# A change to a kernel

A Trainium2 kernel in raw Bass. Each change is traced through the code before it is run; then its result is given, and at the end why.

## The inputs

From the reference program:

~~~python
kernel_name = 'mk_dlrm_tower_d1_rec_r8_9c14e2'
~~~

The reference program's inputs, by name, type and shape:

~~~text
r_dense_t: float32 [2048, 256]
ids: int32 [2048, 26]
tbl_0: float32 [1250, 64]
tbl_1: float32 [1000, 64]
tbl_2: float32 [12500, 64]
tbl_3: float32 [1250, 64]
tbl_4: float32 [125000, 64]
tbl_5: float32 [125000, 64]
tbl_6: float32 [125000, 64]
tbl_7: float32 [1000, 64]
tbl_8: float32 [12500, 64]
tbl_9: float32 [1000, 64]
tbl_10: float32 [1250, 64]
tbl_11: float32 [1250, 64]
tbl_12: float32 [12500, 64]
tbl_13: float32 [12500, 64]
tbl_14: float32 [1250, 64]
tbl_15: float32 [12500, 64]
tbl_16: float32 [12500, 64]
tbl_17: float32 [1250, 64]
tbl_18: float32 [1250, 64]
tbl_19: float32 [1250, 64]
tbl_20: float32 [1250, 64]
tbl_21: float32 [1250, 64]
tbl_22: float32 [1250, 64]
tbl_23: float32 [1250, 64]
tbl_24: float32 [1000, 64]
tbl_25: float32 [12500, 64]
W_top1: float32 [768, 512]
b_top1: float32 [512]
W_top2: float32 [512, 256]
b_top2: float32 [256]
W_top3: float32 [256, 1]
L0_rec_Wd: float32 [128, 256]
L0_rec_gd: float32 [128]
L0_rec_bd: float32 [128]
L0_rec_Ws: float32 [128, 64]
L0_rec_gs: float32 [128]
L0_rec_bs: float32 [128]
L0_rec_Wsi: float32 [32, 26]
L0_rec_gsi: float32 [32]
L0_rec_bsi: float32 [32]
L0_rec_Wl: float32 [512, 528]
L0_rec_gl: float32 [512]
L0_rec_bl: float32 [512]
~~~

## The kernel

This version passes the check below. Parts that the changes do not touch are left out, as marked.

~~~python
from contextlib import ExitStack
import numpy as np
import concourse.bass as bass
from concourse import mybir
F32 = mybir.dt.float32
I32 = mybir.dt.int32
ALU = mybir.AluOpType
ACT = mybir.ActivationFunctionType
AX_X = mybir.AxisListType.X
P = 128
B = 2048
N_SP, D = 26, 64
D_DENSE = 256
E = 128
PROJ = 32
# ... lines 16 to 19 left out
TILE = 128
TILES = B // TILE
# ... lines 22 to 24 left out
BANK = 512
SPB = BANK // PROJ
MIX_BANKS = BLK // SPB
HALF = P // 2
SPH = SPB // 2
QUAD = 4
ONE, X, Y0 = 0, 1, 2
STEPS = 5
BLOCKS = 7
ITEMS = BLOCKS * STEPS
PAD = Y0 + PROJ
QUADS = TILE // QUAD
PLACES = [(0, 0), (33, 4), (65, 8), (97, 14), (115, 19), (89, 24), (61, 29)]
SUM_X_ROW, CONST_ROW = 32, 64
ZBANKS = 4
BANKS = MIX_BANKS
QUARTERS = BANKS * TILES
# ... lines 42 to 48 stand in the diff
    out, at = [], 0
    for c in range(CHUNKS):
        first, last = c * HALF // N_SP, (c * HALF + HALF - 1) // N_SP
        while first <= last:
            bank = first // SPH
            end = min(last + 1, (bank + 1) * SPH)
            out.append((c, first, end - first, bank, at))
            at += end - first
            first = end
    return out, at
def block_rows(k):
    return PLACES[k][0], PROJ - PLACES[k][1]
# ... lines 61 to 63 left out
def tower(nc, io):
    with ExitStack() as ctx:
        def sb(name, shape, dt=F32):
            return ctx.enter_context(nc.sbuf_tensor(name, shape, dt))
        def sem(name):
            return ctx.enter_context(nc.semaphore(name))
        bank_b, bank_c, bank_d = (
            ctx.enter_context(nc.psum_tensor(f"bank_{n}", [P, BANK], F32)) for n in "bcd")
        bank_aw = ctx.enter_context(nc.psum_tensor("bank_aw", [P, 2, BANK], F32))
        bank_z = ctx.enter_context(nc.psum_tensor("bank_z", [P, 3, BANK], F32))
        bank_a = bank_aw[:, 0, :]
        ident = sb("ident", [P, P])
        ones = sb("ones", [P, P])
        eps = sb("eps", [P, 1])
        ids_based = sb("ids_based", [P, (TILES + 1) * 2 * CHUNKS], I32)
# ... lines 79 to 84 left out
        wsi_b = sb("wsi_b", [P, WIN_COLS, PROJ])
        wsi_n = sb("wsi_n", [N_SP, PROJ])
        bs_row = sb("bs_row", [N_SP, E])
        y_bias = sb("y_bias", [P, PROJ])
        wl = sb("wl", [P, STEPS, MAXD])
        fold_w = sb("fold_w", [P, STEPS, 65])
        mask_a = sb("mask_a", [P, 64])
        mask_b = sb("mask_b", [P, STEPS, 64])
# ... lines 93 to 104 left out
        x_t = sb("x_t", [P, B])
        sum_x = sb("sum_x", [P, B])
# ... lines 107 to 110 left out
        row_std = sb("row_std", [P, 2 * CHUNKS])
        row_r = sb("row_r", [P, 2 * CHUNKS])
        mixed = sb("mixed", [P, 2, BANK])
        y = sb("y", [P, 2, 2, BANK])
# ... lines 115 to 120 stand in the diff
        l_sq = sb("l_sq", [P, MAXD])
        l_var = sb("l_var", [P, 1])
        l_std = sb("l_std", [P, 1])
# ... lines 124 to 129 left out
        x_var = sb("x_var", [P, TILES])
        x_std = sb("x_std", [P, TILES])
        x_r = sb("x_r", [P, TILES])
# ... lines 133 to 144 left out
        sum_x_kept = sem("sum_x_kept")
# ... lines 146 to 159 left out
        y_var_done = sem("y_var_done")
        y_std_done = sem("y_std_done")
        y_r_done = sem("y_r_done")
        r_ready = sem("r_ready")
        x_placed = sem("x_placed")
        z_done = sem("z_done")
        zs_kept = sem("zs_kept")
        z_moved = sem("z_moved")
        z_moved_last = sem("z_moved_last")
        z_out = sem("z_out")
# ... lines 170 to 176 left out
        z_kept = sem("z_kept")
        h1_done, h1_kept, h2_done, h2_kept, out_done, out_kept = (
            sem(n) for n in ("h1_done", "h1_kept", "h2_done", "h2_kept", "out_done", "out_kept"))
        stored = sem("stored")
        bank_y = [bank_b, bank_c]
        bank_m = bank_a
        bank_t = bank_g = bank_z[:, 0, :]
        bank_i = bank_z[:, 1, :]
        y_r = bank_i[:, ZQUADS * ITEMS:ZQUADS * ITEMS + 2 * SPB]
        bank_w = bank_aw[:, 1, :]
# ... lines 187 to 196 stand in the diff
            row, n = block_rows(k)
            lowest = PLACES[k][1]
            engine.dma_start(zd[row:row + n, :, :].rearrange("r (j g) i -> r j (g i)", j=QUAD),
                             zx[:, lowest:PROJ, k, :, :].rearrange("j p g i -> p j (g i)")).then_inc(moved, 16)
        block = ctx.enter_context(nc.Block())
        @block.vector
        def _(dve):
            count = [0]
            def step(ins, name=None):
                count[0] += 1
                ins.then_inc(prep, 1)
# ... lines 208 to 212 left out
            def add_row_base(first, end):
                v.tensor_tensor(ids_all[:, 2 * CHUNKS * first:2 * CHUNKS * end].rearrange("p (t n) -> p t n", t=end - first),
                                ids_all[:, 2 * CHUNKS * first:2 * CHUNKS * end].rearrange("p (t n) -> p t n", t=end - first),
                                row_base.rearrange("p (o n) -> p o n", o=1).broadcast_to([P, end - first, 2 * CHUNKS]),
# ... lines 217 to 219 left out
            add_row_base(1, TILES)
            step(v.memset(eps[:], EPS))
            step(v.memset(ones[:], 1.0), "constants")
            dve.wait_ge(s_small, 16 * 7)
            step(v.tensor_reduce(means[:, 0:1], ws_t[:], AX_X, ALU.add))
            step(v.tensor_scalar(means[:, 0:1], means[:, 0:1], -1.0 / E, None, ALU.mult))
            step(v.tensor_scalar(ws_t[:], ws_t[:], means[:, 0:1], None, ALU.add), "ws_centred")
            step(v.memset(gram[:], 0.0))
            step(v.tensor_tensor(gs_row[:], ws_t[:], gs_row[:], ALU.mult))
# ... lines 229 to 288 left out
            def linear_means():
                dve.wait_ge(wl_scaled, STEPS - 1)
                step(v.tensor_scalar(means[:, 0:STEPS], means[:, 0:STEPS], -1.0 / MAXD, None, ALU.mult), "wl_means")
            def square_form(k):
                t, q = divmod(k, BANKS)
                dve.wait_ge(gram_done, k + 1)
                if t:
                    dve.wait_ge(mix_done, min(k - 2, BANKS * t))
                a, b = GROUPS[q][0], GROUPS[q][-1] + 1
                v.tensor_tensor(scaled[:, a:b, :], bank_g[:, 0:(b - a) * P].rearrange("p (c n) -> p c n", n=P),
                                rows[t % 2][:, a:b, :], ALU.mult).then_inc(quad_done, 1)
            def row_mean_square(k):
                t, q = divmod(k, BANKS)
                dve.wait_ge(quad_done, k + 1)
                if t:
                    dve.wait_ge(row_std_done, k - 3)
                a, b = GROUPS[q][0], GROUPS[q][-1] + 1
                v.tensor_reduce(row_var[:, 2 * a:2 * b], scaled[:, a:b, :].rearrange("p c (a d) -> p (c a) d", d=D),
                                AX_X, ALU.add).then_inc(var_done, 1)
            def row_reciprocal(k):
                t, q = divmod(k, BANKS)
                dve.wait_ge(row_std_done, k + 1)
                if t:
                    dve.wait_ge(rows_scaled, k - 3)
                a, b = GROUPS[q][0], GROUPS[q][-1] + 1
                v.reciprocal(row_r[:, 2 * a:2 * b], row_std[:, 2 * a:2 * b]).then_inc(rstd_done, 1)
            def scale_rows(k):
                t, q = divmod(k, BANKS)
                dve.wait_ge(rstd_done, k + 1)
                dve.wait_ge(var_done, k + 1)
                a, b = GROUPS[q][0], GROUPS[q][-1] + 1
                v.tensor_tensor(scaled[:, a:b, :].rearrange("p c (a d) -> p (c a) d", d=D),
                                rows[t % 2][:, a:b, :].rearrange("p c (a d) -> p (c a) d", d=D),
                                row_r[:, 2 * a:2 * b].rearrange("p (n o) -> p n o", o=1)
                                .broadcast_to([P, 2 * (b - a), D]), ALU.mult).then_inc(rows_scaled, 1)
            def keep_y(k, blk):
                dve.wait_ge(y_done, 2 * k + blk + 1)
                if k >= 2:
                    dve.wait_ge(y_squared, 2 * (k - 2) + blk + 1)
                    dve.wait_ge(r_ready, k - 1)
                v.tensor_tensor(
                    y[:, k % 2, blk, :].rearrange("e (s p) -> e s p", p=PROJ),
                    bank_y[blk][:].rearrange("e (s p) -> e s p", p=PROJ),
                    y_bias[:].rearrange("e (o p) -> e o p", o=1).broadcast_to([P, SPB, PROJ]),
                    ALU.add).then_inc(y_kept, 1)
            def y_mean_square(k):
                dve.wait_ge(y_squared, 2 * k + 2)
                if k >= BANKS:
                    dve.wait_ge(y_std_done, k - 3)
                v.tensor_reduce(y_var[:, k % BANKS, :], y_sq[:, k % 2, :, :].rearrange("e a (s p) -> e (a s) p", p=PROJ),
                                AX_X, ALU.add).then_inc(y_var_done, 1)
            def y_reciprocal(k):
                dve.wait_ge(y_std_done, k + 1)
                if k:
                    dve.wait_ge(zs_kept, k)
                    dve.wait_ge(r_ready, k)
                v.reciprocal(y_r, y_std[:, k % BANKS, :]).then_inc(y_r_done, 1)
            def y_scale(k, blk):
                q = k % BANKS
                dve.wait_ge(y_r_done, k + 1)
                if k >= BANKS:
                    dve.wait_ge(z_done, k - 3)
                quad = (2 * q + blk) * (SPB // QUAD)
                ins = v.tensor_tensor(
                    r_vec[:, quad:quad + SPB // QUAD, :, Y0:PAD],
                    y[:, k % 2, blk, :].rearrange("e (g s p) -> e g s p", g=SPB // QUAD, p=PROJ),
                    y_r[:, blk * SPB:(blk + 1) * SPB].rearrange("e (g s o) -> e g s o", s=QUAD, o=1)
# ... lines 356 to 372 stand in the diff
                    dve.wait_ge(z_scaled, t)
                v.reciprocal(l_r[:], l_std[:]).then_inc(l_r_done, 1)
            scale_x(0)
            scale_x(1)
            square_form(0)
            row_mean_square(0)
            row_reciprocal(0)
# ... lines 380 to 405 stand in the diff
                if w == 1:
                    finish_x(2)
                    fold_weights()
                if w == 2:
                    finish_x(3)
                if w == 3:
                    last_step_weights()
# ... lines 413 to 425 stand in the diff
        def _(sp):
            sp.dma_start(ids_based[:], io["ids_based"]).then_inc(s_ids, 16)
            for dst, src in ((ws_t, "ws_t"), (gs_row, "gs_row"), (ident, "ident"), (cols, "cols"),
                             (wd_t, "wd_t"), (wsi_n, "wsi_n"), (bs_row, "bs_row")):
                sp.dma_start(dst[:], io[src]).then_inc(s_small, 16)
            sp.dma_start(dense_t[:], io["dense_t"], max_dma_last_dim=PIECE).then_inc(s_dense, 16)
            sp.dma_start(wsi_b[:], io["wsi_b"], max_dma_last_dim=PIECE).then_inc(s_wsi, 16)
            for dst, src in ((wl, "wl"), (mask_a, "mask_a"), (mask_b, "mask_b")):
                sp.dma_start(dst[:], io[src], max_dma_last_dim=PIECE).then_inc(s_wl, 16)
            for dst, src in ((w1, "w1"), (w2, "w2"), (w3, "w3")):
# ... lines 436 to 445 stand in the diff
                for k in range(BLOCKS):
                    move_in(sp, k, z_moved)
            sp.wait_ge(z_moved, Z_MOVES * (TILES - 1))
            for first, end in ((0, 3 * ZQUADS), (3 * ZQUADS, QUADS)):
# ... lines 450 to 456 stand in the diff
            for first, end in ((0, TILES - 1), (TILES - 1, TILES)):
                sp.wait_ge(out_kept, end)
                sp.dma_start(io["out"].rearrange("b o -> o b")[:, first * TILE:end * TILE],
                             out_row[:, first * TILE:end * TILE]).then_inc(stored, 16)
            sp.wait_ge(stored, 32)
        @block.gpsimd
        def _(pool):
            def gather(k):
                t, q = divmod(k, BANKS)
# ... lines 466 to 469 left out
                if t >= 2:
                    pool.wait_ge(rows_scaled, k - 2 * BANKS + 1)
                for c in GROUPS[q]:
                    for blk in range(2):
                        n = t * 2 * CHUNKS + 2 * c + blk
                        nc.gpsimd.indirect_dma_start(
                            rows[t % 2][:, c, D * blk:D * (blk + 1)], None, io["table"],
# ... lines 477 to 483 stand in the diff
        @block.tensor
        def _(pe):
            pe.wait_ge(s_small, 16 * 7)
# ... lines 487 to 489 left out
            pe.matmul(bank_b[:, 0:P], ws_e[:], ws_e[:], start=True, stop=True).then_inc(pe_prep, 1)
            pe.wait_ge(prep, prep_at["wsi_n"])
            pe.matmul(bank_c[:, 0:PROJ], bs_row[:], wsi_n[:], start=True, stop=True).then_inc(pe_prep, 1)
            pe.wait_ge(s_dense, 16)
            pe.wait_ge(prep, prep_at["y_bias"])
            def dense_product(j):
                for n in range(4):
                    first = (4 * j + n) * TILE
                    for i in range(2):
                        mm = pe.matmul(bank_four[j][:, n * E:(n + 1) * E], dense_t[:, i, first:first + TILE], wd_t[:, i, :],
                                       start=(i == 0), stop=(i == 1))
                mm.then_inc(pe_prep, 1)
            def turn_x(j):
# ... lines 503 to 505 left out
                for n in range(4):
                    mm = pe.transpose(bank_d[:, n * TILE:(n + 1) * TILE], x_row[j % 2][:, n, :], ident[:])
                mm.then_inc(pe_prep, 1)
            def fold():
                pe.wait_ge(prep, prep_at["fold_w"])
                for t in range(STEPS):
                    mm = pe.matmul(bank_l[0:65, :], fold_w[:, t, :], wl[:, t, :], start=(t == 0), stop=(t == STEPS - 1))
                mm.then_inc(fold_done, 1)
            def add_up_x(j):
                if j:
# ... lines 516 to 522 stand in the diff
                pe.wait_ge(gathered[t % 2][q], (t // 2 + 1) * (32 * len(GROUPS[q])))
                if k:
                    pe.wait_ge(quad_done, k)
                for n, c in enumerate(GROUPS[q]):
                    mm = pe.transpose(bank_t[:, n * P:(n + 1) * P], rows[t % 2][:, c, :], ident[:])
                mm.then_inc(turned, 1)
            def gram_product(k):
                pe.wait_ge(turned_kept, k + 1)
                for n, c in enumerate(GROUPS[k % BANKS]):
                    mm = pe.matmul(bank_g[:, n * P:(n + 1) * P], rows_t[:, c, :], gram[:], start=True, stop=True)
                mm.then_inc(gram_done, 1)
            def mix(k):
                q = k % BANKS
                if k == 0:
                    pe.wait_ge(prep, prep_at["wsi_b"])
                pe.wait_ge(rows_scaled, k + 1)
                if k:
                    pe.wait_ge(mix_kept, k)
                wins = [w for w in WINDOWS if w[3] == q]
                for n, (c, s0, num, _, w0) in enumerate(wins):
                    o = (s0 - q * SPH) * PROJ
                    for h in range(2):
                        half = slice(HALF * h, HALF * (h + 1))
                        mm = pe.matmul(bank_m2[:, h, o:o + num * PROJ], scaled[half, c, :], wsi_b[half, w0:w0 + num, :],
                                       start=(n == 0), stop=(n == len(wins) - 1), skip_group_check=True)
                mm.then_inc(mix_done, 1)
            def project(k):
                pe.wait_ge(mix_kept, k + 1)
                for blk in range(2):
                    half = slice(D * blk, D * (blk + 1))
                    if k:
                        pe.wait_ge(y_kept, 2 * (k - 1) + blk + 1)
                    else:
                        pe.wait_ge(prep, prep_at[f"x_row{blk}"])
                    pe.matmul(bank_y[blk][:], gs_row[half, :], mixed[half, k % 2, :], start=True, stop=True)\
                        .then_inc(y_done, 1)
            def interact(k):
                t, q = divmod(k, BANKS)
                if q == 0:
                    pe.wait_ge(x_placed, t + 1)
                if k:
                    pe.wait_ge(zs_kept, k)
                else:
                    pe.wait_ge(prep, prep_at["x_row3"])
                pe.wait_ge(r_ready, k + 1)
                for n in range(ZQUADS):
                    for s in range(QUAD):
                        own = r_vec[:, ZQUADS * q + n, s, :]
                        mm = pe.matmul(bank_i[PROJ * s:PROJ * (s + 1), n * ITEMS:(n + 1) * ITEMS],
                                       own[:, Y0:PAD], own, start=True, stop=True)
                mm.then_inc(z_done, 1)
            def linear(t, steps):
                if steps[0] == 0:
                    if t < TILES - 1:
                        pe.wait_ge(z_moved, Z_MOVES * (t + 1))
                    else:
# ... lines 579 to 588 stand in the diff
                    mm = pe.matmul(bank_lin[t], zd[:, :, s], wl[:, s, :], start=(s == 0), stop=(s == STEPS - 1))
                if steps[-1] == STEPS - 1:
                    mm.then_inc(l_done, 1)
            def turn_z(t):
                pe.wait_ge(z_scaled, t + 1)
                for c in range(3):
                    mm = pe.transpose(bank_lin[t][:, c * P:(c + 1) * P], z_row[:, c * P:(c + 1) * P], ident[:])
                mm.then_inc(z_turned, 1)
# ... lines 597 to 607 stand in the diff
                    for i in range(2):
                        pe.matmul(bank_h1[t][:, k * TILE:(k + 1) * TILE], w1[:, 3 + i, k * P:(k + 1) * P],
                                  dense_t[:, i, t * TILE:(t + 1) * TILE], start=(k + i == 0), stop=False,
                                  skip_group_check=True)
            def first_layer(t, parts):
                if parts[0] == 0:
                    pe.wait_ge(z_kept, t + 1)
                for k in parts:
                    for c in range(3):
                        mm = pe.matmul(bank_h1[t][:, k * TILE:(k + 1) * TILE], w1[:, c, k * P:(k + 1) * P], z_t[:, c, :],
                                       start=False, stop=(c == 2), skip_group_check=True)
# ... lines 619 to 628 stand in the diff
                        mm = pe.matmul(bank_h2[t][:, k * TILE:(k + 1) * TILE], w2[:, c, k * P:(k + 1) * P], h1[:, c, :],
                                       start=(c + k == 0), stop=(c == 3), skip_group_check=True)
# ... lines 631 to 636 stand in the diff
                        pe.wait_ge(h2_kept, 2 * t + c + 1)
                    mm = pe.matmul(bank_o[t][0:1, 0:TILE], w3[:, c:c + 1], h2[:, c, :], start=(c == 0), stop=(c == 1))
                mm.then_inc(out_done, 1)
# ... lines 640 to 656 stand in the diff
                mix(w)
# ... lines 658 to 690 stand in the diff
                third_layer(last)
            dense_product(0)
            dense_product(1)
# ... lines 694 to 698 left out
            for w in range(TAIL):
                old = w >= 1
                turn(w + 1)
                mix(w)
                gram_product(w + 1)
# ... lines 704 to 713 stand in the diff
            end()
        @block.scalar
        def _(act):
            act.wait_ge(prep, prep_at["constants"])
            nc.scalar.activation(warm[:], eps[:], ACT.Sqrt)
            def x_root(j):
                act.wait_ge(pe_prep, 4 + j)
                for n in range(4):
                    t = 4 * j + n
                    ins = nc.scalar.activation(y_sq[:, j // 2, j % 2, n * E:(n + 1) * E], bank_four[j][:, n * E:(n + 1) * E],
                                               ACT.Square, accum_out=x_var[:, t:t + 1])
                ins.then_inc(x_squared, 1)
                act.wait_ge(x_squared, j + 1)
                nc.scalar.activation(x_std[:, 4 * j:4 * j + 4], x_var[:, 4 * j:4 * j + 4], ACT.Sqrt, bias=eps[:],
# ... lines 728 to 734 stand in the diff
                for t in steps:
                    nc.scalar.activation(wl[:, t, :], wl[:, t, :], ACT.Copy, scale=col["gsi_q"][:, t:t + 1],
                                         accum_out=means[:, t:t + 1]).then_inc(wl_scaled, 1)
            def centre_linear(steps):
                act.wait_ge(prep, prep_at["wl_means"])
                act.wait_ge(wl_scaled, STEPS - 1)
                for t in steps:
                    nc.scalar.activation(wl[:, t, :], wl[:, t, :], ACT.Identity, bias=means[:, t:t + 1])\
                        .then_inc(wl_centred, 1)
            def square(k, blk):
                act.wait_ge(y_kept, 2 * k + blk + 1)
                if k >= 2:
                    act.wait_ge(y_var_done, k - 1)
                nc.scalar.activation(y_sq[:, k % 2, blk, :], y[:, k % 2, blk, :], ACT.Square).then_inc(y_squared, 1)
            def y_root(k):
                act.wait_ge(y_var_done, k + 1)
                if k >= BANKS:
# ... lines 752 to 759 stand in the diff
                                     scale=1.0 / PROJ).then_inc(y_std_done, 1)
            def keep_turned(k):
                act.wait_ge(turned, k + 1)
                if k >= BANKS:
                    act.wait_ge(gram_done, k - 3)
                cs = GROUPS[k % BANKS]
                nc.scalar.copy(rows_t[:, cs[0]:cs[-1] + 1, :],
                               bank_t[:, 0:len(cs) * P].rearrange("p (c n) -> p c n", n=P)).then_inc(turned_kept, 1)
            def row_root(k):
                act.wait_ge(var_done, k + 1)
                if k >= BANKS:
                    act.wait_ge(rstd_done, k - 3)
                a, b = GROUPS[k % BANKS][0], GROUPS[k % BANKS][-1] + 1
                nc.scalar.activation(row_std[:, 2 * a:2 * b], row_var[:, 2 * a:2 * b], ACT.Sqrt, bias=eps[:])\
                    .then_inc(row_std_done, 1)
            def keep_mixed(k):
                act.wait_ge(mix_done, k + 1)
                if k >= 2:
                    act.wait_ge(y_done, 2 * (k - 1))
                nc.scalar.copy(mixed[:, k % 2, :].rearrange("p (h n) -> p h n", h=2), bank_m2).then_inc(mix_kept, 1)
            def keep_z(k):
                t, q = divmod(k, BANKS)
                act.wait_ge(z_done, k + 1)
                if q == 0 and t:
                    act.wait_ge(z_out, Z_OUT * t)
                nc.scalar.copy(zs[:, :, ZQUADS * q:ZQUADS * (q + 1), :],
                               bank_i[:, 0:ZQUADS * ITEMS].rearrange("p (g k i) -> p k g i", g=ZQUADS, k=BLOCKS))\
                    .then_inc(zs_kept, 1)
            def place_x(t):
                if t:
                    act.wait_ge(z_done, BANKS * t)
                act.wait_ge(prep, prep_at["end" if t else "x0"])
# ... lines 792 to 798 stand in the diff
                               sum_x[SUM_X_ROW:SUM_X_ROW + 1, t * TILE:(t + 1) * TILE]).then_inc(sumx_placed, 1)
            def linear_root(t):
                act.wait_ge(l_done, t + 1)
                nc.scalar.activation(l_sq[:], bank_lin[t], ACT.Square, accum_out=l_var[:]).then_inc(l_var_done, 1)
                act.wait_ge(l_var_done, t + 1)
                if t:
                    act.wait_ge(l_r_done, t)
                nc.scalar.activation(l_std[:], l_var[:], ACT.Sqrt, bias=eps[:], scale=1.0 / MAXD)\
                    .then_inc(l_std_done, 1)
            def scale_z(t):
# ... lines 809 to 811 left out
                nc.scalar.activation(z_row[:], bank_lin[t][:, 0:USED], ACT.Copy, scale=l_r[:]).then_inc(z_scaled, 1)
            def keep_turned_z(t):
                act.wait_ge(z_turned, t + 1)
                if t:
                    act.wait_ge(h1_done, t)
                for c in range(3):
                    ins = nc.scalar.activation(z_t[:, c, :], bank_lin[t][:, c * P:(c + 1) * P], ACT.Identity,
                                               bias=col["bl"][:, c:c + 1], scale=col["gl"][:, c:c + 1])
                ins.then_inc(z_kept, 1)
            def relu_1(t):
                act.wait_ge(h1_done, t + 1)
                if t:
                    act.wait_ge(h2_done, t)
                for k in range(4):
                    nc.scalar.activation(h1[:, k, :], bank_h1[t][:, k * TILE:(k + 1) * TILE], ACT.Relu,
                                         bias=col["b1"][:, k:k + 1]).then_inc(h1_kept, 1)
            def relu_2(t):
                act.wait_ge(h2_done, t + 1)
                if t:
                    act.wait_ge(out_done, t)
                for k in range(2):
                    nc.scalar.activation(h2[:, k, :], bank_h2[t][:, k * TILE:(k + 1) * TILE], ACT.Relu,
                                         bias=col["b2"][:, k:k + 1]).then_inc(h2_kept, 1)
            def keep_out(t):
                act.wait_ge(out_done, t + 1)
                nc.scalar.copy(out_row[:, t * TILE:(t + 1) * TILE], bank_o[t][0:1, 0:TILE]).then_inc(out_kept, 1)
# ... lines 838 to 840 left out
            x_root(2)
            row_root(0)
            x_root(3)
# ... lines 844 to 872 stand in the diff
                    place_x(tile)
                square(w, 0)
                square(w, 1)
                if w == 2:
# ... lines 877 to 886 stand in the diff
            row_root(w + 1)
            keep_z(w - 1)
# ... lines 889 to 895 stand in the diff
            place_sum_x(last - 1)
            row_root(w + 2)
# ... lines 898 to 928 stand in the diff
            relu_2(last)
            keep_out(last)
def column(a, n=1):
    return np.asarray(a).reshape(n, P).T
def laid_out(x):
# ... lines 934 to 937 left out
    ids = np.asarray(x["ids"]).reshape(TILES, QUAD, QUADS, N_SP).transpose(0, 2, 1, 3)
    ids = ids.reshape(TILES, MIX_BANKS, 2, 2, SPH, N_SP).transpose(0, 2, 3, 1, 4, 5)
    ids = ids.reshape(TILES, 2, 2, CHUNKS, HALF).transpose(2, 4, 0, 3, 1)
    wsi = np.asarray(x["L0_rec_Wsi"])
    wsi_b = np.zeros((P, WIN_COLS, PROJ), f32)
    for c, s0, k, bank, w0 in WINDOWS:
# ... lines 944 to 949 left out
    wl = np.zeros((P, STEPS, MAXD), f32)
    gsi_q = np.ones((P, STEPS), f32)
    bsi_q = np.zeros((P, STEPS), f32)
    mask_a = np.zeros((P, 64), f32)
    mask_b = np.zeros((P, STEPS, 64), f32)
    gsi_p = np.ones((P, 1), f32)
# ... lines 956 to 1013 left out
~~~

## The check

Each version is built for the chip and then run in the instruction-level simulator with its race detector on. The run must end, and the outputs must be finite and agree with the reference within bounds. A version can fail by a data race, a semaphore race, a deadlock, NaN or inf, wrong values, a read of memory that it has not written, or a refusal by the build. The simulator fills memory that was never written with NaN and refuses most reads of bytes that still belong to an earlier tile. The race detector takes semaphore waits and drains, with what follows from them, as order. Queue order serves between TensorE's matmuls and transposes, except in the row-tile case below; on another engine it does not order a compute instruction's write after an earlier compute instruction's read, whatever the distance. It also counts as data races, when nothing orders them, two engines on one PSUM bank and 32-partition quadrant, reads included; two matmuls from different row tiles of one tiling mode into one bank and quadrant; and two Pool instructions in which different Q7 cores both read or both write the same 16 partitions, the cores being counted from each operand's start partition. A wait on an engine's compute instruction covers its earlier compute instructions. Most reads of SBUF or PSUM bytes last written under another tensor's name are refused, padding included.

## Change 1, to the kernel above

~~~diff
--- before.py
+++ after.py
@@ -42,7 +42,7 @@
 TAIL = QUARTERS - BANKS
 ZQUADS = SPB * 2 // QUAD
 Z_MOVES = len(PLACES) * 16
-Z_OUT = 1 * 16
+Z_OUT = 2 * 16
 COLS = [("gd", 1), ("bd", 1), ("gsi_p", 1), ("bsi_p", 1), ("gsi_q", STEPS), ("bsi_q", STEPS), ("gl", 3), ("bl", 3),
         ("b1", 4), ("b2", 2)]
 def chunk_windows():
@@ -115,6 +115,7 @@
         y_sq = sb("y_sq", [P, 2, 2, BANK])
         y_var = sb("y_var", [P, MIX_BANKS, 2 * SPB])
         y_std = sb("y_std", [P, MIX_BANKS, 2 * SPB])
+        y_r_last = sb("y_r_last", [P, 2, 2 * SPB])
         r_vec = sb("r_vec", [P, QUADS, QUAD, ITEMS])
         zs = sb("zs", [P, BLOCKS, QUADS, STEPS])
         zd = sb("zd", [P, TILE, STEPS])
@@ -187,10 +188,11 @@
         bank_l = bank_z[:, 2, :]
         bank_four = [bank_b[:], bank_c[:], bank_l, bank_i]
         bank_m2 = bank_aw[:, :, BANK // 2:]
-        bank_lin = [bank_l] * (TILES - 2) + [bank_t] * 2
-        bank_h1 = [bank_d] * (TILES - 2) + [bank_l, bank_m]
-        bank_h2 = [bank_d] * (TILES - 1) + [bank_b]
-        bank_o = [bank_d] * (TILES - 1) + [bank_c]
+        bank_s = [bank_d[:], bank_l, bank_l, bank_l]
+        bank_lin = [bank_l] * (TILES - 1) + [bank_t]
+        bank_h1 = [bank_d] * (TILES - 1) + [bank_m]
+        bank_h2 = [bank_d] * (TILES - 2) + [bank_b] * 2
+        bank_o = [bank_l] * (TILES - 1) + [bank_c]
         zx = nc.dram_tensor("zx", (QUAD, PROJ, BLOCKS, QUADS, STEPS), F32, kind="Internal").ap()
         prep_at = {}
         def move_in(engine, k, moved):
@@ -356,17 +358,30 @@
                     .broadcast_to([P, SPB // QUAD, QUAD, PROJ]), ALU.mult)
                 if blk:
                     ins.then_inc(r_ready, 1)
-            def y_mean_square_block(k, blk):
+            def y_mean_square_block(n, blk):
+                k = QUARTERS - 2 + n
                 dve.wait_ge(y_squared, 2 * k + blk + 1)
                 dve.wait_ge(y_std_done, k - 3)
                 v.tensor_reduce(y_var[:, k % BANKS, blk * SPB:(blk + 1) * SPB],
                                 y_sq[:, k % 2, blk, :].rearrange("e (s p) -> e s p", p=PROJ),
                                 AX_X, ALU.add).then_inc(y_var_done, 1)
-            def y_reciprocal_block(k, blk):
-                dve.wait_ge(y_std_done, k + blk + 1)
-                dve.wait_ge(zs_kept, k)
+            def y_reciprocal_block(n, blk):
+                k = QUARTERS - 2 + n
+                dve.wait_ge(y_std_done, k + n + blk + 1)
                 part = slice(blk * SPB, (blk + 1) * SPB)
-                v.reciprocal(y_r[:, part], y_std[:, k % BANKS, part]).then_inc(y_r_done, 1)
+                v.reciprocal(y_r_last[:, n, part], y_std[:, k % BANKS, part]).then_inc(y_r_done, 1)
+            def y_scale_block(n, blk):
+                k = QUARTERS - 2 + n
+                dve.wait_ge(y_r_done, k + n + blk + 1)
+                dve.wait_ge(z_done, k - 3)
+                quad = (2 * (k % BANKS) + blk) * (SPB // QUAD)
+                ins = v.tensor_tensor(
+                    r_vec[:, quad:quad + SPB // QUAD, :, Y0:PAD],
+                    y[:, k % 2, blk, :].rearrange("e (g s p) -> e g s p", g=SPB // QUAD, p=PROJ),
+                    y_r_last[:, n, blk * SPB:(blk + 1) * SPB].rearrange("e (g s o) -> e g s o", s=QUAD, o=1)
+                    .broadcast_to([P, SPB // QUAD, QUAD, PROJ]), ALU.mult)
+                if blk:
+                    ins.then_inc(r_ready, 1)
             def linear_reciprocal(t):
                 dve.wait_ge(l_std_done, t + 1)
                 if t:
@@ -380,26 +395,24 @@
             scale_rows(0)
             finish_x(0)
             scale_x(2)
-            for w in range(QUARTERS):
+            for w in range(QUARTERS - 1):
                 tile, q = divmod(w, BANKS)
-                new, ahead, old = True, w + 1 < QUARTERS, w >= 1
-                if old:
+                if w >= 1:
                     y_mean_square(w - 1)
                     y_reciprocal(w - 1)
                     y_scale(w - 1, 0)
                     y_scale(w - 1, 1)
-                if q == 3 and 1 <= tile < TILES - 1:
+                if q == 2 and 1 <= tile < TILES - 1:
                     linear_reciprocal(tile - 1)
-                if ahead:
-                    square_form(w + 1)
-                    row_mean_square(w + 1)
-                if new:
+                if w == QUARTERS - 2:
                     keep_y(w, 0)
-                if ahead:
-                    row_reciprocal(w + 1)
-                    scale_rows(w + 1)
-                if new:
-                    keep_y(w, 1)
+                square_form(w + 1)
+                row_mean_square(w + 1)
+                if w < QUARTERS - 2:
+                    keep_y(w, 0)
+                row_reciprocal(w + 1)
+                scale_rows(w + 1)
+                keep_y(w, 1)
                 if w == 0:
                     finish_x(1)
                     scale_x(3)
@@ -413,13 +426,15 @@
                 if w == 4:
                     last_step_mean()
                     linear_means()
-            end = QUARTERS - 1
-            y_mean_square_block(end, 0)
-            y_mean_square_block(end, 1)
-            for blk in range(2):
-                y_reciprocal_block(end, blk)
-                dve.wait_ge(y_r_done, end + blk + 1)
-                y_scale(end, blk)
+            for n in range(2):
+                if n == 1:
+                    keep_y(QUARTERS - 1, 0)
+                    keep_y(QUARTERS - 1, 1)
+                y_mean_square_block(n, 0)
+                y_mean_square_block(n, 1)
+                for blk in range(2):
+                    y_reciprocal_block(n, blk)
+                    y_scale_block(n, blk)
             linear_reciprocal(TILES - 2)
             linear_reciprocal(TILES - 1)
         @block.sync
@@ -436,10 +451,12 @@
                 sp.dma_start(dst[:], io[src], max_dma_last_dim=PIECE).then_inc(s_top, 16)
             sp.wait_ge(prep, prep_at["zd"])
             for t in range(TILES - 1):
-                sp.wait_ge(zs_kept, BANKS * (t + 1))
                 if t:
                     sp.wait_ge(z_moved, Z_MOVES * t)
-                sp.dma_start(zx.rearrange("j p k g i -> (j p) k g i"), zs[:]).then_inc(z_out, 16)
+                for first, end in ((0, 2 * ZQUADS), (2 * ZQUADS, QUADS)):
+                    sp.wait_ge(zs_kept, BANKS * t + end // ZQUADS)
+                    sp.dma_start(zx.rearrange("j p k g i -> (j p) k g i")[:, :, first:end, :], zs[:, :, first:end, :])\
+                        .then_inc(z_out, 16)
                 sp.wait_ge(z_out, Z_OUT * (t + 1))
                 if t:
                     sp.wait_ge(l_done, t)
@@ -450,7 +467,7 @@
                 sp.wait_ge(zs_kept, BANKS * (TILES - 1) + end // ZQUADS)
                 sp.dma_start(zx.rearrange("j p k g i -> (j p) k g i")[:, :, first:end, :], zs[:, :, first:end, :])\
                     .then_inc(z_out, 16)
-            sp.wait_ge(z_out, Z_OUT * (TILES + 1))
+            sp.wait_ge(z_out, Z_OUT * TILES)
             sp.wait_ge(l_done, TILES - 1)
             for k in range(2, BLOCKS):
                 move_in(sp, k, z_moved)
@@ -477,7 +494,7 @@
                             bass.IndirectOffsetOnAxis(ap=ids_all[:, n:n + 1], axis=0)).then_inc(gathered[t % 2][q], 16)
             for k in range(QUARTERS):
                 gather(k)
-            pool.wait_ge(z_out, Z_OUT * (TILES + 1))
+            pool.wait_ge(z_out, Z_OUT * TILES)
             pool.wait_ge(l_done, TILES - 1)
             for k in range(2):
                 move_in(nc.gpsimd, k, z_moved_last)
@@ -516,7 +533,9 @@
                     pe.wait_ge(sum_x_kept, j)
                 else:
                     pe.wait_ge(prep, prep_at["end"])
-                pe.matmul(bank_d[:], ones[:], x_t[:, j * BANK:(j + 1) * BANK], start=True, stop=True)\
+                if j:
+                    pe.wait_ge(z_kept, j)
+                pe.matmul(bank_s[j], ones[:], x_t[:, j * BANK:(j + 1) * BANK], start=True, stop=True)\
                     .then_inc(sum_x_done, 1)
             def turn(k):
                 t, q = divmod(k, BANKS)
@@ -579,10 +598,11 @@
                         pe.wait_ge(z_moved, Z_MOVES * t + 16 * (BLOCKS - 2))
                         pe.wait_ge(z_moved_last, 16 * 2)
                     pe.wait_ge(sumx_placed, t + 1)
-                    if t == TILES - 2:
+                    if t == TILES - 1:
                         pe.wait_ge(quad_done, QUARTERS)
                     if t:
                         pe.wait_ge(z_kept, t)
+                        pe.wait_ge(out_kept, min(t, TILES - 2))
                     else:
                         pe.wait_ge(wl_centred, STEPS)
                 for s in steps:
@@ -597,11 +617,9 @@
             def first_dense(t):
                 if t == 0:
                     pe.wait_ge(s_top, 16 * 3)
-                    pe.wait_ge(sum_x_kept, 4)
-                elif t < TILES - 2:
-                    pe.wait_ge(out_kept, t)
-                elif t == TILES - 2:
-                    pe.wait_ge(z_kept, t)
+                    pe.wait_ge(sum_x_kept, 1)
+                elif t < TILES - 1:
+                    pe.wait_ge(h2_kept, 2 * t)
                 else:
                     pe.wait_ge(mix_kept, QUARTERS)
                 for k in range(4):
@@ -619,10 +637,11 @@
                 if parts[-1] == 3:
                     mm.then_inc(h1_done, 1)
             def second_layer(t):
-                if t == TILES - 2:
-                    pe.wait_ge(out_kept, t)
-                if t == TILES - 1:
+                if t < TILES - 2:
+                    pe.wait_ge(h1_kept, 4 * t + 4)
+                else:
                     pe.wait_ge(y_kept, 2 * QUARTERS)
+                    pe.wait_ge(h2_kept, 2 * t)
                 for c in range(4):
                     pe.wait_ge(h1_kept, 4 * t + c + 1)
                     for k in range(2):
@@ -631,6 +650,8 @@
                 mm.then_inc(h2_done, 1)
             def third_layer(t):
                 for c in range(2):
+                    if c == 0 and t < 3:
+                        pe.wait_ge(sum_x_kept, t + 2)
                     if c == 0 and t < TILES - 1:
                         pe.wait_ge(h2_kept, 2 * t + 2)
                     if t == TILES - 1:
@@ -640,17 +661,15 @@
             def upper(w):
                 tile, q = divmod(w, BANKS)
                 if q == 0 and tile >= 2:
-                    first_layer(tile - 2, range(4))
-                if q == 1 and tile >= 2:
-                    second_layer(tile - 2)
-                if q == 2:
-                    if tile >= 2:
-                        third_layer(tile - 2)
-                    if tile >= 1:
-                        linear(tile - 1, range(STEPS))
+                    third_layer(tile - 2)
+                if q == 0 and tile >= 1:
+                    first_dense(tile - 1)
+                if q == 1 and tile >= 1:
+                    linear(tile - 1, range(STEPS))
+                if q == 2 and tile >= 1:
+                    first_layer(tile - 1, range(4))
                 if q == 3 and tile >= 1:
-                    first_dense(tile - 1)
-                    turn_z(tile - 1)
+                    second_layer(tile - 1)
             def end():
                 w, last = TAIL, TILES - 1
                 turn(w + 1)
@@ -658,33 +677,33 @@
                 gram_product(w + 1)
                 project(w)
                 interact(w - 1)
-                first_layer(last - 2, range(4))
+                third_layer(last - 2)
                 first_dense(last - 1)
                 turn(w + 2)
                 mix(w + 1)
                 gram_product(w + 2)
                 project(w + 1)
                 interact(w)
-                second_layer(last - 2)
+                linear(last - 1, range(0, 1))
+                mix(w + 2)
                 turn(w + 3)
-                mix(w + 2)
+                linear(last - 1, range(1, 2))
+                project(w + 2)
                 gram_product(w + 3)
-                third_layer(last - 2)
-                project(w + 2)
+                linear(last - 1, range(2, 3))
                 interact(w + 1)
-                linear(last - 1, range(0, 1))
+                linear(last - 1, range(3, 4))
                 mix(w + 3)
-                linear(last - 1, range(1, 2))
+                linear(last - 1, range(4, STEPS))
                 project(w + 3)
-                linear(last - 1, range(2, STEPS))
                 interact(w + 2)
                 first_dense(last)
+                turn_z(last - 1)
                 interact(w + 3)
-                turn_z(last - 1)
                 first_layer(last - 1, range(4))
                 second_layer(last - 1)
+                linear(last, range(STEPS))
                 third_layer(last - 1)
-                linear(last, range(STEPS))
                 turn_z(last)
                 first_layer(last, range(4))
                 second_layer(last)
@@ -704,10 +723,12 @@
                 if w < 3:
                     turn_x(w + 1)
                 project(w)
+                if w >= BANKS and w % BANKS == 2:
+                    turn_z(w // BANKS - 1)
                 if old:
                     interact(w - 1)
-                if 3 <= w < 7:
-                    add_up_x(w - 3)
+                if w in (3, 7, 11, 15):
+                    add_up_x(w // BANKS)
                 if w == 2:
                     fold()
                 upper(w)
@@ -728,7 +749,7 @@
                                      scale=1.0 / E).then_inc(act_prep, 1)
             def keep_sum_x(j):
                 act.wait_ge(sum_x_done, j + 1)
-                nc.scalar.copy(sum_x[SUM_X_ROW:SUM_X_ROW + 1, j * BANK:(j + 1) * BANK], bank_d[SUM_X_ROW:SUM_X_ROW + 1, :])\
+                nc.scalar.copy(sum_x[SUM_X_ROW:SUM_X_ROW + 1, j * BANK:(j + 1) * BANK], bank_s[j][SUM_X_ROW:SUM_X_ROW + 1, :])\
                     .then_inc(sum_x_kept, 1)
             def scale_linear(steps):
                 act.wait_ge(fold_done, 1)
@@ -752,8 +773,9 @@
                     act.wait_ge(y_r_done, k - 3)
                 nc.scalar.activation(y_std[:, k % BANKS, :], y_var[:, k % BANKS, :], ACT.Sqrt, bias=eps[:],
                                      scale=1.0 / PROJ).then_inc(y_std_done, 1)
-            def y_root_block(k, blk):
-                act.wait_ge(y_var_done, k + blk + 1)
+            def y_root_block(n, blk):
+                k = QUARTERS - 2 + n
+                act.wait_ge(y_var_done, k + n + blk + 1)
                 act.wait_ge(y_r_done, k - 3)
                 part = slice(blk * SPB, (blk + 1) * SPB)
                 nc.scalar.activation(y_std[:, k % BANKS, part], y_var[:, k % BANKS, part], ACT.Sqrt, bias=eps[:],
@@ -792,7 +814,7 @@
                 nc.scalar.copy(r_vec[:, :, :, X],
                                x_t[:, t * TILE:(t + 1) * TILE].rearrange("p (j g) -> p g j", j=QUAD)).then_inc(x_placed, 1)
             def place_sum_x(t):
-                act.wait_ge(sum_x_kept, 4 if t else 1)
+                act.wait_ge(sum_x_kept, t // BANKS + 1)
                 if t:
                     act.wait_ge(l_done, t)
                 nc.scalar.copy(zd[SUM_X_ROW:SUM_X_ROW + 1, :, 0],
@@ -844,29 +866,28 @@
             for w in range(TAIL):
                 tile, q = divmod(w, BANKS)
                 old = w >= 1
+                if w in (4, 8, 12, 16):
+                    keep_sum_x(tile - 1)
                 if q == 0 and tile >= 2:
-                    keep_turned_z(tile - 2)
+                    relu_2(tile - 2)
                 if q == 1 and tile >= 2:
-                    relu_1(tile - 2)
-                if q == 2 and tile >= 2:
-                    relu_2(tile - 2)
-                if q == 3 and tile >= 2:
                     keep_out(tile - 2)
+                if q == 3 and tile >= 1:
+                    relu_1(tile - 1)
                 keep_turned(w + 1)
                 if old:
                     y_root(w - 1)
-                if q == 3 and tile >= 1:
+                if q == 2 and tile >= 1:
                     linear_root(tile - 1)
-                if 4 <= w < 8:
-                    keep_sum_x(w - 4)
                 keep_mixed(w)
-                if q == 3 and tile >= 1:
+                if q == 2 and tile >= 1:
                     scale_z(tile - 1)
+                    keep_turned_z(tile - 1)
                 if q == 1 and tile >= 1:
                     place_sum_x(tile - 1)
                 row_root(w + 1)
                 if w == 5:
-                    centre_linear(range(0, 2))
+                    centre_linear(range(STEPS))
                 if old:
                     keep_z(w - 1)
                 if q == 0:
@@ -877,10 +898,8 @@
                     scale_linear(range(1, 3))
                 if w == 3:
                     scale_linear(range(3, STEPS))
-                if w == 5:
-                    centre_linear(range(2, STEPS))
             w, last = TAIL, TILES - 1
-            keep_turned_z(last - 2)
+            relu_2(last - 2)
             keep_turned(w + 1)
             y_root(w - 1)
             keep_mixed(w)
@@ -889,7 +908,7 @@
             place_x(last)
             square(w, 0)
             square(w, 1)
-            relu_1(last - 2)
+            keep_out(last - 2)
             keep_turned(w + 2)
             y_root(w)
             keep_mixed(w + 1)
@@ -898,31 +917,30 @@
             keep_z(w)
             square(w + 1, 0)
             square(w + 1, 1)
-            relu_2(last - 2)
+            keep_mixed(w + 2)
+            y_root(w + 1)
             keep_turned(w + 3)
-            y_root(w + 1)
-            keep_mixed(w + 2)
+            square(w + 2, 0)
+            keep_z(w + 1)
             row_root(w + 3)
-            keep_z(w + 1)
-            square(w + 2, 0)
             square(w + 2, 1)
-            keep_out(last - 2)
+            y_root_block(0, 0)
+            y_root_block(0, 1)
             keep_mixed(w + 3)
-            y_root(w + 2)
+            linear_root(last - 1)
             square(w + 3, 0)
             square(w + 3, 1)
-            y_root_block(w + 3, 0)
+            y_root_block(1, 0)
+            y_root_block(1, 1)
             keep_z(w + 2)
-            y_root_block(w + 3, 1)
-            linear_root(last - 1)
             scale_z(last - 1)
             keep_z(w + 3)
             place_sum_x(last)
             keep_turned_z(last - 1)
             relu_1(last - 1)
             relu_2(last - 1)
+            linear_root(last)
             keep_out(last - 1)
-            linear_root(last)
             scale_z(last)
             keep_turned_z(last)
             relu_1(last)
~~~

### Trace

1. The hunks, in diff order.
- `Z_OUT` goes from 16 to 32.
- `y_r_last` [P, 2, 32] is new in SBUF, 256 bytes per partition.
- Banks are reassigned. `bank_s` is d, l, l, l. `bank_lin` is l for t 0..14, then t. `bank_h1` is d for 0..14, then m. `bank_h2` is d for 0..13, then b, b. `bank_o` is l for 0..14, then c.
- DVE: the block helpers take n (k = 62 + n), `y_scale_block` is new, the loop stops at w = 62, `keep_y(62, 0)` moves early, and `linear_reciprocal` moves to q 2.
- SP: `zs` leaves in two halves per tile, and the `z_out` totals change.
- PE: `add_up_x` moves to w 3, 7, 11, 15. Waits change in `linear`, `first_dense`, `second_layer` and `third_layer`. `upper`, `end` and `turn_z` are reordered.
- ACT: the order follows PE, and `place_sum_x` waits `t // BANKS + 1`.

2. `z_out`. Tile t issues halves [0,16) after `zs_kept` 4t+2 and [16,32) after 4t+4, then waits 32(t+1). Could the ACT wait in `keep_z(4t)` for 32t be met by later increments? Tile t's DMAs need `zs_kept` 4t+2, which follows that wait on ACT. The last tile adds two DMAs at 63 and 64, so the total is 15·32+32 = 512 = `Z_OUT * TILES`, on SP and Pool alike. The Trainium skill's DMA page warns that intermediate counts of a shared semaphore prove nothing; every wait here is for a full total. `zx` is rewritten only after `z_moved` reaches 112t. Closed.

3. `bank_l` in the loop.
- w=5: `linear(0)` waits `wl_centred` 5, hence `wl_means`, which is after the fold.
- w=6: `turn_z(0)` waits `z_scaled` 1.
- w=7: `add_up_x(1)` waits `z_kept` 1.
- w=8: `third_layer(0)` waits `sum_x_kept` 2 and `h2_kept` 2. ACT runs `keep_sum_x(1)` and `relu_2(0)` first at w=8.
- w=9: `linear(1)` waits `out_kept` 1, and ACT runs `keep_out(0)` at w=9.
- w=16: `third_layer(2)` waits `sum_x_kept` 4, given by `keep_sum_x(3)` at ACT w=16.

For t≥3 no sum remains. `h2_kept` 2t+2 follows `h1_kept`, `h1_done` and `z_kept` t+1, so the turned z has been read. No pair stays open.

4. `bank_d`. `first_dense(0)` at w=4 waits `sum_x_kept` 1. `first_dense(t)` waits `h2_kept` 2t from `relu_2(t-1)` at ACT w=4t+4, the same trip. `first_layer` continues the group at q 2, and nothing else now writes bank d between. `second_layer` overwrites it only after `h1_kept` 4t+4; `relu_1` is first at q 3. Groups do not cut each other's written bits.

5. Does `keep_sum_x(0)`, now ahead of `keep_turned(5)` at w=4, hang? It needs `add_up_x(0)`, PE w=3, which waits `prep_at["end"]`. The defining line is left out. The old PE also waited there at w=3 before `turn(5)`, and DVE w=4 needs `gram_done` 6 for `square_form(5)` before its closing steps. That step therefore lies in DVE trip 3 or earlier, reachable without ACT's w=4. It closes.

6. A middle q 2 trip, w=10. ACT runs `y_root(9)`, `linear_root(1)`, `keep_mixed(10)`, `scale_z(1)`. DVE runs `y_scale(9, 1)`, then `linear_reciprocal(1)`. PE has done `linear(1)` at w=9 and waits `z_scaled` 2 after `project(10)`, before `interact(9)`. DVE needs only `zs_kept` 9 and `z_done` 7 or so, both from earlier trips. No cycle. `l_var` reuse: `linear(t)` waits `z_kept` t, which ACT raises after the earlier root, so the write after read is ordered. `scale_z`'s waits are left out.

7. `place_sum_x(t)` at w=4t+5 needs `sum_x_kept` t//4+1: t=3 needs 1, t=4 needs 2 (kept at w=8). It reads columns in j = t//4, and row 32 of `zd` is protected by `l_done` t.

8. DVE tail counts. Whole blocks 0..61 leave `y_var_done`, `y_std_done` and `y_r_done` at 62. For n=0 the blocks give 63, 64, and k+n+blk+1 is 63, 64. For n=1 they give 65, 66, and 63+1+0+1 = 65, then 66. `r_ready` goes to 63 and 64 on blk 1 only, matching `interact(62)` and `interact(63)`. `square(63)` waits `y_var_done` 62, the reduction of k=61. `keep_y(63)` waits `r_ready` 62 before replacing `y[:, 1]`.

9. `y_r_last`: written by `reciprocal`, read after the matching `y_r_done`, under that name, in SBUF. Dropping the `zs_kept` wait is safe because `bank_i` is no longer touched. The last PSUM `y_r` is k=61, read before `r_ready` 62, on which `interact(61)` waits.

10. Tail order on four engines. `mix(62)` has `rows_scaled` 63 from DVE w=61. `turn(63)` has `quad_done` 63. `project(62)` needs `keep_mixed(62)`, placed before `keep_turned(63)`. `keep_y(62, 0)` follows `y_scale(61)` and `y_done` 125, so ACT's `square(62, 0)` passes. `gram_product(63)` then has `turned_kept` 64, and DVE does `square_form(63)`. `interact(61)` has `zs_kept` 61 and `r_ready` 62; `keep_z(61)` follows. `row_root(63)` frees `row_reciprocal(63)`, then `keep_y(62, 1)`, `square(62, 1)`, and the n=0 roots. Nothing circles.

11. Further: `mix(63)`, `keep_mixed(63)`, `project(63)`, `keep_y(63)`, the squares, the n=1 roots. `linear(14)` ended after `mix(63)`, so `linear_root(14)` passes. `interact(62)` frees `keep_z(62)`. DVE reaches `linear_reciprocal(14)` after `y_scale_block(1, 1)`; `scale_z(14)` frees `turn_z(14)`, then `interact(63)` frees `keep_z(63)`. ACT has `scale_z(14)` before `keep_z(63)`, the order PE needs.

12. Last banks. `linear(14)` waits `out_kept` 14 from `keep_out(13)`, which ACT does before `keep_turned(62)`. The `quad_done` wait it lost guarded `bank_t`, which it no longer uses. `linear(15)` in `bank_t` waits `quad_done` 64. `first_dense(15)` in bank a waits `mix_kept` 64. `second_layer(14)` in bank b waits `y_kept` 128; `second_layer(15)` adds `h2_kept` 30, so the shared bank b is read first. `linear_root(15)` precedes `keep_out(14)` on ACT, and PE likewise runs `linear(15)` before `third_layer(14)`. `third_layer(14)` in bank l follows `z_kept` 15 through `h2_kept` 30.

13. `centre_linear(range(STEPS))` gives five increments at ACT w=5 after `place_sum_x(0)`, and needs only `wl_means` from DVE w=4. `linear(0)` at PE w=5 gets `zs_kept` 4 through SP and `sumx_placed` 1.

14. Forecast: no open access or cycle is found. The riskiest new access is the triple use of `bank_l` by z, sums and outputs; it closes by `pe.wait_ge(out_kept, min(t, TILES - 2))` with `pe.wait_ge(sum_x_kept, t + 2)` and `pe.wait_ge(z_kept, j)`. The remaining risk sits in the omitted lines. The version should pass.

Verdict before the run: it passes the check (chance of passing: 88 in 100).

### Result

The version passed the check. It also gave the right result on a Trainium2 chip.

## Why change 1 passed

A near version failed with a data race:

~~~text
PsumBankConflict: PSUM bank conflict (core 0): PE WRITE(bank_d) and the earlier Activation READ(bank_d) both use PSUM bank 2, partitions 0-31, and nothing orders them: the earlier instruction is Activation instruction #708 and engine PE is only synchronized with Activation instructions through #705.
Prior Instruction I-10296 : ACT Activation out=[dt.float32@h1_set+384:[[512, 128], [1, 128]]] in=[dt.float32@bank_d_set+384:[[512, 128], [1, 128]], dt.float32@cols_set+23:[[26, 128], [1, 1]], 1, 0] func=ActivationFunctionType.Relu  update:S[h1_kept]++1
[cut]
~~~

From that version to this one:

~~~diff
--- before.py
+++ after.py
@@ -192,5 +192,5 @@
         bank_lin = [bank_l] * (TILES - 1) + [bank_t]
         bank_h1 = [bank_d] * (TILES - 1) + [bank_m]
-        bank_h2 = [bank_d] * (TILES - 1) + [bank_b]
+        bank_h2 = [bank_d] * (TILES - 2) + [bank_b] * 2
         bank_o = [bank_l] * (TILES - 1) + [bank_c]
         zx = nc.dram_tensor("zx", (QUAD, PROJ, BLOCKS, QUADS, STEPS), F32, kind="Internal").ap()
@@ -638,6 +638,9 @@
                     mm.then_inc(h1_done, 1)
             def second_layer(t):
-                if t == TILES - 1:
+                if t < TILES - 2:
+                    pe.wait_ge(h1_kept, 4 * t + 4)
+                else:
                     pe.wait_ge(y_kept, 2 * QUARTERS)
+                    pe.wait_ge(h2_kept, 2 * t)
                 for c in range(4):
                     pe.wait_ge(h1_kept, 4 * t + c + 1)
~~~

The easiest place to break is `second_layer(14)`, called in `end()` right after `first_layer(last - 1, range(4))`. `bank_h1[14]` is `bank_d`. `relu_1(14)` releases h1 one slice at a time, and the c = 0 matmul starts after `pe.wait_ge(h1_kept, 4 * t + c + 1)`, while slices 1 to 3 may still be read.

The line that keeps it right is `bank_h2 = [bank_d] * (TILES - 2) + [bank_b] * 2`: h2 now lies in another bank. There `y_kept` 128 covers the earlier reads of `bank_b`, and `h2_kept` 30 covers `relu_2(14)` before `second_layer(15)`.

The near version kept h2 of tile 14 in `bank_d`. Its message names a Relu read at `bank_d_set+384` (slice 3, #708), with PE synchronized only through #705 (slice 0). The tile is not printed; 14 is likely. For tiles 0 to 13 `relu_1` precedes `keep_turned(w+1)` on ACT, and `gram_product` waits `turned_kept` before `second_layer`. The new `4 * t + 4` wait states that order directly.

The kernel before the change had the same per-slice waits. Tile 14's h1 was in `bank_l` there, and tiles up to 13 had the `turned_kept` wait.

The deciding rule, two engines on one PSUM bank and quadrant with nothing ordering them, comes from the check and the message. The Trainium skill's PSUM page also calls this a hardware error.

The trace in hindsight. Steps 4 and 12 decided it: `h1_kept` 4t+4 for `bank_d`, then `bank_b` with `y_kept` 128 and `h2_kept` 30. Neither asked the sharpest question, whether `relu_1(14)` still reads while `second_layer(14)` writes. Step 14 ranked `bank_l` as riskiest; the near run broke in `bank_d`.

Step 6 is false in "DVE needs only `zs_kept` 9 and `z_done` 7 or so, both from earlier trips". `y_scale(9, ...)` waits `z_done` 6, and `y_reciprocal(9)` also needs `y_std_done` 10 from `y_root(9)` in the same trip, ahead of `linear_root(1)`. Step 13 is false in "needs only `wl_means`": `centre_linear` also waits `wl_scaled` 4.

Step 5's place for `prep_at["end"]` rested on left-out lines. The pass settles it for this build. Step 3's "after the fold" can be read in the printed code: `linear_means` waits `wl_scaled` 4, and `scale_linear` waits `fold_done` 1 before it raises `wl_scaled`.

To carry over. When a tail is reordered or banks are reassigned so that a layer's input and output share a PSUM bank, check that per-slice waits cover every remaining slice read of that bank, especially in tail tiles where no later wait on the reading engine stands between.
